# Moving the last projection store and the last context store across the block boundaries of the SP queue, and the first context loads into the last attention trip

A Trainium2 kernel in raw Bass, reviewed for correctness before it was run.

## The reference

~~~python
import numpy as np
import jax
import jax.numpy as jnp
def _softmax(x, axis=-1):
    return jax.nn.softmax(x, axis=axis)
def _gelu(x):
    return jax.nn.gelu(x, approximate=True)
def _silu(x):
    return jax.nn.silu(x)
def _sigmoid(x):
    return jax.nn.sigmoid(x)
def _layernorm(x, axis=-1, eps=1e-05):
    m = jnp.mean(x, axis=axis, keepdims=True)
    v = jnp.var(x, axis=axis, keepdims=True)
    return (x - m) / jnp.sqrt(v + eps)
def _scatter_add(tgt, idx, src, axis=0):
    return tgt.at[idx].add(src)
def _segment_sum(src, seg, n):
    return jax.ops.segment_sum(src, seg, n)
kernel_name = 'mk_vit_tower_d1_tok_img1024_r4_a5115e'
def setup_inputs(seed: int=0):
    np.random.seed(seed)
    _w = jnp.asarray
    def _rec_inputs():
        import jax
        import jax.numpy as jnp
        _rk = jax.random.key(seed)
        x = -0.00016672 + 0.999947 * jax.random.normal(jax.random.fold_in(_rk, 1), (64, 3, 96, 96), jnp.float32)
        return x
    x = _rec_inputs()
    def _L0_tok_setup():
        import jax, jax.numpy as jnp
        import numpy as np
        IMG = 96
        P = 16
        C = 3
        D = 256
        B = 64
        key = jax.random.key(seed)
        kx, kw, kb = jax.random.split(key, 3)
        fan_in = C * P * P
        bound = 1.0 / np.sqrt(fan_in)
        x = jax.random.normal(kx, (B, C, IMG, IMG), dtype=jnp.float32)
        W = jax.random.uniform(kw, (D, fan_in), dtype=jnp.float32, minval=-bound, maxval=bound)
        b = jax.random.uniform(kb, (D,), dtype=jnp.float32, minval=-bound, maxval=bound)
        return {'x': x, 'W': W, 'b': b}
    _L0_tok_all = _L0_tok_setup()
    _L0_tok_in = {k: v for k, v in _L0_tok_all.items() if k in ('W', 'b')}
    del _L0_tok_all
    def _L0_attn_setup():
        import jax, jax.numpy as jnp
        import numpy as np
        LN_EPS = 1e-05
        NUM_HEAD = 16
        key = jax.random.key(seed)
        ks = jax.random.split(key, 10)
        B, S, E = (2, 512, 256)
        sc = 0.02
        return {'x': jax.random.normal(ks[0], (B, S, E), jnp.float32), 'wq': jax.random.normal(ks[1], (E, E), jnp.float32) * sc, 'bq': jax.random.normal(ks[2], (E,), jnp.float32) * sc, 'wk': jax.random.normal(ks[3], (E, E), jnp.float32) * sc, 'bk': jax.random.normal(ks[4], (E,), jnp.float32) * sc, 'wv': jax.random.normal(ks[5], (E, E), jnp.float32) * sc, 'bv': jax.random.normal(ks[6], (E,), jnp.float32) * sc, 'wo': jax.random.normal(ks[7], (E, E), jnp.float32) * sc, 'bo': jax.random.normal(ks[8], (E,), jnp.float32) * sc, 'gamma': jnp.ones((E,), jnp.float32), 'beta': jnp.zeros((E,), jnp.float32)}
    _L0_attn_all = _L0_attn_setup()
    _L0_attn_in = {k: v for k, v in _L0_attn_all.items() if k in ('wq', 'bq', 'wk', 'bk', 'wv', 'bv', 'wo', 'bo', 'gamma', 'beta')}
    del _L0_attn_all
    def _L0_ffn_setup():
        import jax, jax.numpy as jnp
        import numpy as np
        NUM_EXPERTS = 8
        EXPERT_CAPACITY = 2.0
        key = jax.random.key(seed)
        k1, k2, k3, k4 = jax.random.split(key, 4)
        B, T, C, H, E = (4, 1024, 256, 1024, NUM_EXPERTS)
        x = jax.random.normal(k1, (B, T, C), jnp.float32)
        gate_w = jax.random.normal(k2, (C, E), jnp.float32) * 0.02
        w1 = jax.random.normal(k3, (E, C, H), jnp.float32) * 0.02
        w2 = jax.random.normal(k4, (E, H, C), jnp.float32) * 0.02
        return {'x': x, 'gate_w': gate_w, 'w1': w1, 'w2': w2}
    _L0_ffn_all = _L0_ffn_setup()
    _L0_ffn_in = {k: v for k, v in _L0_ffn_all.items() if k in ('gate_w', 'w1', 'w2')}
    del _L0_ffn_all
    return {'x': x, 'L0_tok_W': _L0_tok_in['W'], 'L0_tok_b': _L0_tok_in['b'], 'L0_attn_wq': _L0_attn_in['wq'], 'L0_attn_bq': _L0_attn_in['bq'], 'L0_attn_wk': _L0_attn_in['wk'], 'L0_attn_bk': _L0_attn_in['bk'], 'L0_attn_wv': _L0_attn_in['wv'], 'L0_attn_bv': _L0_attn_in['bv'], 'L0_attn_wo': _L0_attn_in['wo'], 'L0_attn_bo': _L0_attn_in['bo'], 'L0_attn_gamma': _L0_attn_in['gamma'], 'L0_attn_beta': _L0_attn_in['beta'], 'L0_ffn_gate_w': _L0_ffn_in['gate_w'], 'L0_ffn_w1': _L0_ffn_in['w1'], 'L0_ffn_w2': _L0_ffn_in['w2']}
def reference(x, L0_tok_W, L0_tok_b, L0_attn_wq, L0_attn_bq, L0_attn_wk, L0_attn_bk, L0_attn_wv, L0_attn_bv, L0_attn_wo, L0_attn_bo, L0_attn_gamma, L0_attn_beta, L0_ffn_gate_w, L0_ffn_w1, L0_ffn_w2):
    import jax
    import jax.numpy as jnp
    def _L0_tok_ref(x, W, b):
        import jax, jax.numpy as jnp
        import numpy as np
        IMG = 96
        P = 16
        C = 3
        D = 256
        B = 64
        Bsz, Cc, H, Wd = x.shape
        gh, gw = (H // P, Wd // P)
        patches = x.reshape(Bsz, Cc, gh, P, gw, P).transpose(0, 2, 4, 1, 3, 5)
        patches = patches.reshape(Bsz, gh * gw, Cc * P * P)
        return jnp.einsum('bnf,df->bnd', patches, W) + b
    def _L0_attn_ref(x, wq, bq, wk, bk, wv, bv, wo, bo, gamma, beta):
        import jax, jax.numpy as jnp
        import numpy as np
        LN_EPS = 1e-05
        NUM_HEAD = 16
        B, S, E = x.shape
        H = NUM_HEAD
        D = E // H
        Q = x @ wq + bq
        K = x @ wk + bk
        V = x @ wv + bv
        Q = Q.reshape(B * H, S, D)
        K = K.reshape(B * H, S, D)
        V = V.reshape(B * H, S, D)
        scores = jnp.einsum('bqd,bkd->bqk', Q, K) / jnp.sqrt(jnp.float32(D))
        attn = jax.nn.softmax(scores, axis=-1)
        ctx = jnp.einsum('bqk,bkd->bqd', attn, V)
        ctx = ctx.reshape(B, S, E)
        out = ctx @ wo + bo
        out = out + x
        mu = jnp.mean(out, axis=-1, keepdims=True)
        var = jnp.var(out, axis=-1, keepdims=True)
        out = (out - mu) * jax.lax.rsqrt(var + LN_EPS) * gamma + beta
        return out
    def _L0_ffn_ref(x, gate_w, w1, w2):
        import jax, jax.numpy as jnp
        import numpy as np
        NUM_EXPERTS = 8
        EXPERT_CAPACITY = 2.0
        B, T, C = x.shape
        E = gate_w.shape[1]
        cap = int(EXPERT_CAPACITY * T / E)
        scores = jnp.einsum('BTC,CE->BTE', x, gate_w)
        probs = jax.nn.softmax(scores, axis=-1)
        probs_et = jnp.transpose(probs, (0, 2, 1))
        top_p, top_idx = jax.lax.top_k(probs_et, cap)
        xin = jnp.take_along_axis(x[:, None, :, :], top_idx[..., None], axis=2)
        h = jax.nn.gelu(jnp.einsum('BElC,ECH->BElH', xin, w1), approximate=False)
        y = jnp.einsum('BElH,EHC->BElC', h, w2)
        y = y * top_p[..., None]
        b_idx = jnp.arange(B)[:, None, None]
        out = jnp.zeros((B, T, C), x.dtype).at[b_idx, top_idx].add(y)
        return out
    h = _L0_tok_ref(x, L0_tok_W, L0_tok_b)
    h = h + _L0_attn_ref(_layernorm(h, axis=-1), L0_attn_wq, L0_attn_bq, L0_attn_wk, L0_attn_bk, L0_attn_wv, L0_attn_bv, L0_attn_wo, L0_attn_bo, L0_attn_gamma, L0_attn_beta)
    h = h + _L0_ffn_ref(_layernorm(h, axis=-1), L0_ffn_gate_w, L0_ffn_w1, L0_ffn_w2)
    return h
_drawn_inputs = setup_inputs
def setup_inputs(seed=0):
    import zlib
    import numpy as np
    out = dict(_drawn_inputs(seed))
    spreads = {'L0_attn_gamma': (1.0, 0.2), 'L0_attn_beta': (0.0, 0.1)}
    factors = {'L0_attn_wq': 8.0,
     'L0_attn_bq': 8.0,
     'L0_attn_wk': 8.0,
     'L0_attn_bk': 8.0,
     'L0_attn_wv': 5.237,
     'L0_attn_bv': 8.0,
     'L0_attn_wo': 5.009,
     'L0_attn_bo': 4.436,
     'L0_ffn_gate_w': 3.791,
     'L0_ffn_w1': 3.341,
     'L0_ffn_w2': 3.267}
    for name, (base, spread) in spreads.items():
        noise = np.random.default_rng([zlib.crc32(name.encode()), seed]).standard_normal(out[name].shape)
        drawn = base * np.exp(spread * noise) if base else spread * noise
        out[name] = jnp.asarray(drawn.astype(out[name].dtype))
    for name, factor in factors.items():
        out[name] = (out[name] * factor).astype(out[name].dtype)
    return out
~~~

## The kernel before

This version passed the check below.

Parts that the change does not touch are left out, as marked.

~~~python
from contextlib import ExitStack
import numpy as np
import concourse.bass as bass
from concourse import mybir
F32 = mybir.dt.float32
F32R = mybir.dt.float32r
PARTS = ((0, 0), (0, 1), (1, 0))
ALU = mybir.AluOpType
ACT = mybir.ActivationFunctionType
AX = mybir.AxisListType.X
P = 128
B, C, IMG, PATCH = 64, 3, 96, 16
G = IMG // PATCH
N = G * G
D = 256
KD = D // P
KF = C * PATCH * PATCH // P
HEADS, HD = 16, 16
E, CAP = 8, 2 * N // 8
HID = 1024
KH = HID // P
UB = 6
UT = UB * N
NU = -(-B // UB)
LASTB = B - (NU - 1) * UB
TT = 3 * N
T = NU * UT
SLOTS = B * CAP
PSLOTS = NU * UB * CAP
TS = 3 * CAP
LN_EPS = 1e-5
M_ID = 0
M_BLK = M_ID + P
M_I36 = M_BLK + TT
M_LOW = M_I36 + N
M_IOTA = M_LOW + N
M_M8 = M_IOTA + TS
M_A3 = M_M8 + 8
M_END = M_A3 + 3
AB = 8
AU = B // AB
AI = HEADS // 2
CST = 2 * 16
# ... lines 44 to 66 left out
def build(nc, x, tok_w, tok_b, wq, bq, wk, bk, wv, bv, wo, bo, gamma, beta, gate_w, w1, w2, masks, out):
    def dram(name, shape):
        return nc.dram_tensor(name, shape, F32).ap()
# ... lines 70 to 79 left out
    with top:
        def sem(name):
            return top.enter_context(nc.semaphore(name))
        def sb(ctx, name, shape):
            return ctx.enter_context(nc.sbuf_tensor(name, shape, F32))
        def sbr(ctx, name, shape):
            return ctx.enter_context(nc.sbuf_tensor(name, shape, F32R))
        def parts(ctx, name, shape):
            return [sbr(ctx, name + "_hi", shape), sbr(ctx, name + "_lo", shape)]
        def psum(ctx, name):
            return ctx.enter_context(nc.psum_tensor(name, [P, 512], F32))
# ... lines 91 to 101 left out
        s_parted = sem("waits_parted")
        def part_waits(eng):
            eng.sem_inc(s_parted, 1)
        bv_bc, bo_bc, ga_bc, be_bc = (rowb[:, k, :] for k in range(4))
# ... lines 106 to 108 left out
        WTS = 14
# ... lines 110 to 118 left out
        s_x1T, s_x1Tc = sem("x1T_done"), sem("x1T_copied")
        s_qk, s_qkc, s_v, s_vc = sem("qk_done"), sem("qk_copied"), sem("v_done"), sem("v_copied")
        s_qkst, s_vst = sem("qk_stored"), sem("v_stored")
        s_wTl, s_pTl, s_x1Tl = sem("wT_low"), sem("patches_low"), sem("x1T_low")
        s_bq4, s_wp = sem("bq_scaled"), sem("weights_permuted")
        cs = [sb(top, f"cs{k}", [P, AB, AI, HD]) for k in range(2)]
        cN = [sb(top, f"cN{k}", [TT, 2, D]) for k in range(2)]
        s_c_in = [sem("ctx_in0"), sem("ctx_in1")]
        stage = ExitStack()
        qs = sb(stage, "qs", [P, KD, UT])
        ks = sb(stage, "ks", [P, KD, UT])
        vs = sb(stage, "vs", [TT, 2, D])
        qst = [sb(stage, f"qst{k}", [P, HEADS, N]) for k in range(2)]
        kst = [sb(stage, f"kst{k}", [P, HEADS, N]) for k in range(2)]
        vb = [sb(stage, f"vb{k}", [TT, 3, HEADS, 3, HD + 1]) for k in range(2)]
        Qc = [sb(stage, f"Qc{k}", [P, HEADS * N]) for k in range(2)]
        Kbd0 = sb(stage, "Kbd0", [P, HEADS, AB, N])
        Kc = sb(stage, "Kc", [P, HEADS * N])
        SC, PT, PV = bank[0:4], bank[6:8], bank[4:6]
# ... lines 138 to 141 left out
        s_S, s_red, s_sub, s_exp = sem("scores_done"), sem("max_done"), sem("max_subtracted"), sem("exp_done")
        s_T, s_Tc, s_PV, s_rc, s_ctx = sem("probs_turned"), sem("probsT_copied"), sem("PV_done"), sem("rec_done"), sem("ctx_done")
        s_cst = [sem("ctx_stored0"), sem("ctx_stored1")]
        def load_qk(sp, i, par):
            for dst, src in ((qst, q_load), (kst, k_load)):
                sp.dma_start(dst[par][:].rearrange("p j t -> p (j t)"), src[bass.ds(i * P, P), :]).then_inc(s_q_in[par], 16)
        def load_v(sp, i, par):
            for s in range(AB):
                t0 = (i * AB + s) * N
                src = v_flat[bass.ds(t0 * D, N * D)].rearrange("(g k d) -> k g d", k=N, d=HD)
                r0 = s % 3 * N
                sp.dma_start(vb[par][r0:r0 + N, s // 3, :, s % 3, 0:HD], src).then_inc(s_v_in[par], 16)
        def order(dve, i, par, uses):
            dve.wait_ge(s_q_in[par], uses * 2 * 16)
            dve.wait_ge(s_Kbd, i * 4)
            nc.vector.tensor_copy(Kc[:].rearrange("p (t j) -> p t j", j=HEADS),
                                  kst[par][:].rearrange("p j t -> p t j")).then_inc(s_Kc, 1)
            if not (isinstance(i, int) and i < 2):
                dve.wait_ge(s_S, (i - 1) * AI)
            nc.vector.tensor_copy(Qc[par][:].rearrange("p (t j) -> p t j", j=HEADS),
                                  qst[par][:].rearrange("p j t -> p t j")).then_inc(s_Qc, 1)
        def block_keys(Kbd, quarters=range(4)):
            mask = mk[:, M_M8:M_M8 + AB].unsqueeze(1).unsqueeze(3).to_broadcast([P, 4, AB, N])
            kg = Kc[:].rearrange("p (g k) -> p g k", k=N)
            for q in quarters:
                nc.gpsimd.tensor_tensor(Kbd[:, 4 * q:4 * q + 4], mask,
                                        kg[:, 4 * q:4 * q + 4, :].unsqueeze(2).to_broadcast([P, 4, AB, N]),
                                        ALU.mult).then_inc(s_Kbd, 1)
        def load_contexts(sp, i, par):
            src = c_d[bass.ds(i * UT, UT), :].rearrange("(u t) e -> t u e", u=2)
            sp.dma_start(cN[par][:], src).then_inc(s_c_in[par], 16)
        with ExitStack() as ctx, nc.allow_non_contiguous_dma(reason="bias columns"):
            XP = C * UB * G
            xraw = [sb(ctx, f"xraw{k}", [XP, PATCH * IMG]) for k in range(2)]
            xr = sb(ctx, "xr", [XP, G, PATCH * PATCH])
            wnat = sb(ctx, "wnat", [P, KD, C * PATCH * PATCH])
            wT = parts(ctx, "wT", [P, KF, D])
            wq_s, wk_s, wv_s = (sb(ctx, n, [P, KD, D]) for n in ("wq_s", "wk_s", "wv_s"))
            wq_p, wk_p, wv_p = (parts(ctx, n, [P, KD, D]) for n in ("wq_p", "wk_p", "wv_p"))
            pT = parts(ctx, "pT", [P, KF, UT])
            hTs = sb(ctx, "hTs", [P, KD, UT])
            x1s = sb(ctx, "x1s", [TT, 2, D])
            x1Ts = parts(ctx, "x1Ts", [P, KD, UT])
            st = sb(ctx, "st", [TT, 2, 6])
            mv = sb(ctx, "mv", [TT, 2, 2])
            rs = sb(ctx, "rs", [TT, 2])
            ve = sb(ctx, "ve", [TT, 2])
            def patch_block(q, gg):
                src = bank[q][:, gg * 2 * XP:(gg + 1) * 2 * XP].rearrange("p (f c r) -> p f c r", f=2, c=C)
                dst = [t[:].rearrange("p (c f) (r g) -> p g f c r", c=C, g=G)[:, 2 * q + gg] for t in pT]
                return src, dst
            hT_ps, h_ps, x1T_ps, q_ps, k_ps, v_ps = bank[3], bank[4], bank[5], bank[6], bank[7], bank[5]
            with nc.Block() as block:
                @block.sync
                def _(sp):
                    def load_x(i, par):
                        nb = LASTB if isinstance(i, int) and i == NU - 1 else UB
                        for c in range(C):
                            src = x[bass.ds(i * UB, nb), c, :, :].rearrange("b (g r) w -> b g (r w)", g=G)
                            sp.dma_start(xraw[par][c * UB * G:c * UB * G + nb * G, :], src).then_inc(s_x[par], 16)
                    sp.dma_start(wnat[:], tok_w.rearrange("(h p) f -> p h f", p=P)).then_inc(s_const, 16)
                    sp.dma_start(mk[:], masks).then_inc(s_const, 16)
                    load_x(0, 0)
                    load_x(1, 1)
                    sp.dma_start(colb[:, 0, :], tok_b.rearrange("(h p) -> p h", p=P)).then_inc(s_wts, 16)
                    for k, v in ((1, bq), (2, bk)):
                        for h in range(KD):
                            src = v.rearrange("(j h d o) -> h d j o", h=KD, d=HD // KD, o=1)[h]
                            sp.dma_start(colb[:, k, h:h + 1], src).then_inc(s_wts, 16)
                    for k, v in enumerate((bv, bo, gamma, beta)):
                        sp.dma_start(rowb[:, k, :], v.partition_broadcast(TT)).then_inc(s_wts, 16)
                    for dst, v in ((wq_s, wq), (wk_s, wk), (wv_s, wv), (wo_s, wo), (gate_s, gate_w)):
                        sp.dma_start(dst[:], v.rearrange("(k p) n -> p k n", p=P)).then_inc(s_wts, 16)
                    def store(j):
                        sp.wait_ge(s_vc, j + 1)
                        sp.wait_ge(s_qkc, j * 4 + 4)
                        part_waits(sp)
                        sp.dma_start(v_d[bass.ds(j * UT, UT), :].rearrange("(u t) e -> t u e", u=2), vs[:]).then_inc(s_vst, 16)
                        for dst, src in ((q_store, qs), (k_store, ks)):
                            for h in range(KD):
                                sp.dma_start(dst[h][:, bass.ds(j * UB, UB), :],
                                             src[:, h, :].rearrange("p (b t) -> p b t", t=N)).then_inc(s_qkst, 16)
                    def body(i, par, uses):
                        sp.wait_ge(s_xr, i + 1)
                        if not (isinstance(i, int) and i >= NU - 2):
                            load_x(i + 2, par)
                        if not (isinstance(i, int) and i == 0):
                            store(i - 1)
                        if isinstance(i, int) and i >= NU - 2:
                            k = i - (NU - 2)
                            sp.wait_ge(s_qkst, 64 * 3)
                            sp.wait_ge(s_vst, 16 * 3)
                            sp.wait_ge(s_one, 2)
                            load_qk(sp, k, k)
                            load_v(sp, k, k)
                    over_units(sp, body)
                    store(NU - 1)
                @block.gpsimd
                def _(pool):
                    nc.gpsimd.memset(nh[:], -0.5).then_inc(s_nh, 1)
                    for k in range(2):
                        nc.gpsimd.memset(vb[k][:], 0.0).then_inc(s_z, 1)
                    pool.wait_ge(s_nh, 1)
                    pool.wait_ge(s_wts, WTS * 16)
                    def body(i, par, uses):
                        pool.wait_ge(s_hve, i + 1)
                        nc.gpsimd.tensor_tensor(rs[:], ve[:], nh[:], ALU.pow).then_inc(s_hrs, 1)
                        pool.wait_ge(s_x1, i + 1)
                        nc.gpsimd.tensor_tensor(x1b[:, bass.ds(i * 2, 2), :], x1s[:], two(bo_bc), ALU.add).then_inc(s_x1b, 1)
                    over_units(pool, body)
                    pool.wait_ge(s_Kc, 1)
                    block_keys(Kbd0, (0, 1))
                @block.tensor
                def _(pe):
                    pe.wait_ge(s_const, 32)
                    for k in range(KF):
                        for h in range(KD):
                            last = nc.tensor.transpose(bank[k // 2][:, (k % 2) * D + h * P:(k % 2) * D + (h + 1) * P],
                                                       wnat[:, h, k * P:(k + 1) * P], ident)
                    last.then_inc(s_wTt, 1)
                    pe.wait_ge(s_wTl, 3)
                    def patches(i, par, uses):
                        pe.wait_ge(s_xr, i + 1)
                        pe.wait_ge(s_pTl, i * 3)
                        part_waits(pe)
                        for q in range(3):
                            for n in range(4):
# ... lines 269 to 271 left out
                    def turn_normed(j):
                        pe.wait_ge(s_x1, j + 1)
                        pe.wait_ge(s_vc, j)
                        for h in range(KD):
                            for u in range(2):
                                last = nc.tensor.transpose(x1T_ps[:, h * UT + u * TT:h * UT + (u + 1) * TT],
                                                           x1s[:, u, h * P:(h + 1) * P], ident[0:TT, 0:TT])
                        last.then_inc(s_x1T, 1)
                    def project(j):
# ... lines 281 to 289 left out
                        last.then_inc(s_v, 1)
                        pe.wait_ge(s_qkc, j * 4)
                        for w, ps in ((wq_p, q_ps), (wk_p, k_ps)):
                            for h in range(KD):
                                for k in range(KD):
                                    for a, b in PARTS:
                                        last = nc.tensor.matmul(ps[:, h * UT:(h + 1) * UT], w[a][:, k, h * P:(h + 1) * P],
                                                                x1Ts[b][:, k, :], start=(k == 0 and (a, b) == PARTS[0]),
                                                                stop=(k == KD - 1 and (a, b) == PARTS[-1]))
# ... lines 299 to 329 left out
                def _(act):
# ... lines 331 to 345 left out
                    def queries_keys(j):
                        act.wait_ge(s_qkst, j * 64)
                        for n, (dst, ps, scale) in enumerate(((qs, q_ps, HD ** -0.5), (ks, k_ps, 1.0))):
                            act.wait_ge(s_qk, j * 2 + n + 1)
                            for h in range(KD):
                                nc.scalar.activation(dst[:, h, :], ps[:, h * UT:(h + 1) * UT], ACT.Identity,
                                                     bias=colb[:, n + 1, h:h + 1], scale=scale).then_inc(s_qkc, 1)
                    def body(i, par, uses):
                        lag = not (isinstance(i, int) and i == 0)
# ... lines 355 to 371 left out
                def _(dve):
# ... lines 373 to 397 left out
                    for k in range(KD):
# ... lines 399 to 401 left out
                        for dst, src in views:
                            nc.vector.tensor_copy(dst[0], src).then_inc(s_wp, 1)
                            count += 1
                            dve.wait_ge(s_wp, count)
                            nc.vector.tensor_tensor(dst[1], src, dst[0], ALU.subtract).then_inc(s_wp, 1)
                            count += 1
                    dve.wait_ge(s_z, 2)
# ... lines 409 to 411 left out
                    def copy_values(j):
                        dve.wait_ge(s_v, j + 1)
                        dve.wait_ge(s_vst, j * 16)
                        nc.vector.tensor_tensor(vs[:], v_ps[0:TT, :].rearrange("p (u e) -> p u e", u=2), two(bv_bc),
                                                ALU.add).then_inc(s_vc, 1)
                    def body(i, par, uses):
                        if not last_unit(i):
# ... lines 419 to 424 left out
                        for u in range(2):
                            nc.vector.bn_stats(st[:, u, :], h_ps[0:TT, u * D:(u + 1) * D]).then_inc(s_hbn, 1)
                        nc.vector.tensor_tensor(hb[:, bass.ds(i * 2, 2), :], h_ps[0:TT, :].rearrange("p (u e) -> p u e", u=2),
                                                two(be_bc), ALU.add).then_inc(s_hb, 1)
                        dve.wait_ge(s_hbn, (i + 1) * 2)
                        part_waits(dve)
                        for u in range(2):
                            nc.vector.bn_aggr(mv[:, u, :], st[:, u, :]).then_inc(s_hag, 1)
# ... lines 433 to 440 left out
                                                           rs[:, u:u + 1], ALU.subtract, ALU.mult)
                        last.then_inc(s_x1, 1)
                    over_units(dve, body)
                    low_normed(NU - 1)
                    order(dve, 0, 0, 1)
                    dve.wait_ge(s_pTl, NU * 3)
                    dve.wait_ge(s_hTc, NU * 2)
                    copy_values(NU - 1)
                    dve.wait_ge(s_vc, NU)
                    for k in range(6):
                        fill = 1.0 if k in (4, 5) else 0.0
                        nc.vector.memset(bank[k][:], fill).then_inc(s_zb, 1)
        with ExitStack() as ctx:
            Kbd = [Kbd0, sb(ctx, "Kbd1", [P, HEADS, AB, N])]
            mx = [sb(ctx, f"mx{k}", [P, AB]) for k in range(4)]
            pr = [sb(ctx, f"probs{k}", [P, AB * N]) for k in range(4)]
            pT = [sb(ctx, f"probsT{k}", [TT, 3 * P]) for k in range(2)]
            rc = [sb(ctx, f"rc{k}", [P, AB]) for k in range(2)]
            pad = sb(ctx, "pad", [T - B * N, D])
            width = [TT, TT, (AB - 6) * N]
            def item(i, par, m):
                if m < AI:
                    return i, par, m
                return None if isinstance(i, int) and i == AU - 1 else (i + 1, 1 - par, m - AI)
            with nc.Block() as block:
                @block.sync
                def _(sp):
                    sp.wait_ge(s_pad, 1)
                    sp.dma_start(c_d[B * N:T, :], pad[:]).then_inc(s_cst[0], 16)
                    def body(i, par, uses):
                        if not (isinstance(i, int) and i >= AU - 2):
                            sp.wait_ge(s_Kc, i + 1)
                            sp.wait_ge(s_Qc, i + 1)
                            if isinstance(i, int) and i == 0:
                                sp.wait_ge(s_qkst, 64 * NU)
                                sp.wait_ge(s_vst, 16 * NU)
                            load_qk(sp, i + 2, par)
                        if not (isinstance(i, int) and i >= AU - 2):
                            sp.wait_ge(s_PV, (i + 1) * AI)
                            part_waits(sp)
                            load_v(sp, i + 2, par)
                        sp.wait_ge(s_ctx, (i + 1) * AI)
                        part_waits(sp)
                        for h in range(2):
                            sp.dma_start(c_view[h][:, bass.ds(i * AB * AI, AB * AI), :],
                                         cs[par][64 * h:64 * h + N].rearrange("p s m d -> p (s m) d")).then_inc(s_cst[par], 16)
                    over_units(sp, body, AU)
                    sp.wait_ge(s_cst[0], (AU // 2 - 1) * CST + 16)
                    sp.wait_ge(s_cst[1], (AU // 2 - 1) * CST)
                    load_contexts(sp, 0, 0)
                    load_contexts(sp, 1, 1)
                @block.gpsimd
                def _(pool):
                    nc.gpsimd.memset(pad[:], 0.0).then_inc(s_pad, 1)
                    block_keys(Kbd0, (2, 3))
                    def body(i, par, uses):
                        if not (isinstance(i, int) and i == AU - 1):
                            pool.wait_ge(s_Kc, i + 2)
                            pool.wait_ge(s_S, i * AI)
                            block_keys(Kbd[1 - par])
                    over_units(pool, body, AU)
                @block.vector
                def _(dve):
                    def find_max(i, par, m):
                        n, b = i * AI + m, m % 4
                        dve.wait_ge(s_S, n + 1)
                        nc.vector.tensor_reduce(mx[b][:], SC[b][:, 0:AB * N].rearrange("p (s k) -> p s k", k=N), AX,
                                                ALU.max).then_inc(s_red, 1)
                    def subtract_max(i, par, m):
                        n, b = i * AI + m, m % 4
                        dve.wait_ge(s_red, n + 1)
                        if not (isinstance(n, int) and n < 4):
                            dve.wait_ge(s_T, n - 3)
                        nc.vector.tensor_tensor(pr[b][:].rearrange("p (s k) -> p s k", k=N),
                                                SC[b][:, 0:AB * N].rearrange("p (s k) -> p s k", k=N),
                                                mx[b][:].unsqueeze(2).to_broadcast([P, AB, N]), ALU.subtract).then_inc(s_sub, 1)
                    def values_of(m):
                        return PV[m % 2][:, 0:AB * (HD + 1)].rearrange("p (s d) -> p s d", d=HD + 1)
                    def invert_sums(i, par, m):
                        dve.wait_ge(s_PV, i * AI + m + 1)
                        nc.vector.reciprocal(rc[m % 2][:], values_of(m)[:, :, HD]).then_inc(s_rc, 1)
                    def context(i, par, m, uses):
                        dve.wait_ge(s_rc, i * AI + m + 1)
                        if m == 0:
                            dve.wait_ge(s_cst[par], (uses - 1) * CST + 16 * (1 - par))
                        nc.vector.tensor_tensor(cs[par][:, :, m], values_of(m)[:, :, 0:HD],
                                                rc[m % 2][:].unsqueeze(2).to_broadcast([P, AB, HD]), ALU.mult).then_inc(s_ctx, 1)
                    def body(i, par, uses):
                        for m in range(AI):
                            nxt2 = item(i, par, m + 2)
                            before = (i, par, m - 1) if m > 0 else (i - 1, 1 - par, AI - 1)
                            if isinstance(i, int) and i == 0 and m == 0:
                                before = None
# ... lines 534 to 539 left out
                            if before:
                                context(*before, uses)
                            if m == 0 and not (isinstance(i, int) and i == AU - 1):
                                order(dve, i + 1, 1 - par, uses + par)
                    find_max(0, 0, 0)
                    find_max(0, 0, 1)
                    subtract_max(0, 0, 0)
                    subtract_max(0, 0, 1)
                    over_units(dve, body, AU)
                    invert_sums(AU - 1, (AU - 1) % 2, AI - 1)
                    context(AU - 1, (AU - 1) % 2, AI - 1, AU // 2)
                @block.scalar
                def _(act):
                    def exponent(i, par, m):
                        act.wait_ge(s_sub, i * AI + m + 1)
                        nc.scalar.activation(pr[m % 4][:], pr[m % 4][:], ACT.Exp).then_inc(s_exp, 1)
                    def copy_turned(i, par, m):
# ... lines 557 to 573 left out
                def _(pe):
# ... lines 575 to 596 left out
                    def values(i, par, m):
                        n, b = i * AI + m, m % 2
                        pe.wait_ge(s_Tc, n + 1)
                        if not (isinstance(n, int) and n < 2):
                            pe.wait_ge(s_ctx, n - 1)
                        for h in range(2):
                            for c in range(3):
# ... lines 604 to 609 left out
                    def body(i, par, uses):
                        for m in range(AI):
# ... lines 612 to 616 left out
                            if m == 0:
                                pe.wait_ge(s_v_in[par], uses * AB * 16)
                            values(i, par, m)
                    scores(0, 0, 0)
# ... lines 621 to 628 left out
        S = {n: sem(n) for n in names}
# ... lines 630 to 637 left out
        QW = KD * HID // 4
# ... lines 639 to 652 left out
        with ExitStack() as ctx:
            cT = [sb(ctx, f"cT{k}", [P, KD, UT]) for k in range(2)]
            n1 = sb(ctx, "n1", [TT, 2, D])
            x2 = [sb(ctx, f"x2_{k}", [TT, 2, D]) for k in range(2)]
            x2T = sb(ctx, "x2T", [P, KD, UT])
            stA, stB = sb(ctx, "stA", [TT, 2, 6]), sb(ctx, "stB", [TT, 2, 6])
            mvA, mvB = sb(ctx, "mvA", [TT, 2, 2]), sb(ctx, "mvB", [TT, 2, 2])
# ... lines 660 to 664 left out
            gr = sb(ctx, "gr", [TT, 2])
            ge = sb(ctx, "ge", [TT, 2, E])
            pr = [sb(ctx, f"pr{k}", [TT, 2, E]) for k in range(2)]
            X = sb(ctx, "X", [TT, 2, E, N])
            gt, eq = (ctx.enter_context(nc.sbuf_tensor(n, [TT, 2, E, N], BF16)) for n in ("gt", "eq"))
            lowb = ctx.enter_context(nc.sbuf_tensor("lowb", [TT, E, N], BF16))
            rank = sb(ctx, "rank", [TT, 2, E])
            Sm = sb(ctx, "Sm", [TT, 2, E, TS])
            SP = sb(ctx, "SP", [TT, 2, E, TS])
            SPTs = sb(ctx, "SPTs", [TT, 2, 2 * TT])
            o_ps, x2T_ps, cT_ps, B_ps, xin_ps, spt_ps = bank[0], bank[1], bank[2], bank[3:5], bank[5:7], bank[7]
            g_ps = spt_ps[0:TT, 4 * TT:4 * TT + 2 * E]
            def stages(i):
                return [not isinstance(i, int) or 0 <= i - k < NU for k in range(3)]
            def over_stages(eng, body, between=None):
                over_units(eng, body)
                if between:
                    between()
                body(NU, NU % 2, NU // 2 + 1)
                body(NU + 1, (NU + 1) % 2, (NU + 1) // 2 + 1)
            with nc.Block() as block:
                def halves(ap):
                    return ap.rearrange("p (u e) -> p u e", u=2)
                @block.sync
                def _(sp):
                    sp.dma_start(w1s[:], w1[0].rearrange("(k p) n -> p k n", p=P)).then_inc(s_w1, 16)
                    sp.dma_start(w2s[:], w2[0].rearrange("(k p) n -> p k n", p=P)).then_inc(s_w2, 16)
                    sp.wait_ge(s_cst[0], AU // 2 * CST + 16)
                    sp.wait_ge(s_cst[1], AU // 2 * CST)
                    def body(i, par, uses):
                        if not (isinstance(i, int) and i >= NU - 2):
                            sp.wait_ge(S["c_turned"], i + 1)
                            load_contexts(sp, i + 2, par)
                    over_units(sp, body)
                    sp.wait_ge(S["SPT_stored"], NU * 16)
                @block.gpsimd
                def _(pool):
                    i36 = mk[0:TT, M_I36:M_I36 + N].unsqueeze(1).to_broadcast([TT, E, N])
                    def norms(i):
                        pool.wait_ge(S["r_ve"], i + 1)
                        nc.gpsimd.tensor_tensor(rsA[:], veA[:], nh[:], ALU.pow).then_inc(S["r_rs"], 1)
                        pool.wait_ge(S["h2_ve"], i + 1)
                        pool.wait_ge(S["x2_done"], i)
                        nc.gpsimd.tensor_tensor(rsB[:], veB[:], nh[:], ALU.pow).then_inc(S["h2_rs"], 1)
                    def spreadable(j, par):
                        pool.wait_ge(S["p_done"], j + 1)
                        pool.wait_ge(S["Bp_done"], j * 2)
                        for u in range(2):
                            nc.gpsimd.tensor_tensor(X[:, u], pr[par][:, u, :].unsqueeze(2).to_broadcast([TT, E, N]), i36,
                                                    ALU.mult).then_inc(S["X_done"], 1)
                    def weighted_slots(j, par):
                        pool.wait_ge(S["SPT_done"], j)
                        for u in range(2):
                            pool.wait_ge(S["S_done"], j * 2 + u + 1)
                            nc.gpsimd.tensor_tensor(SP[:, u], Sm[:, u], pr[par][:, u, :].unsqueeze(2).to_broadcast([TT, E, TS]),
# ... lines 720 to 730 left out
                def _(dve):
                    def stats(i, src, st, mv, ve, name, between=lambda step: None):
                        for u in range(2):
                            nc.vector.bn_stats(st[:, u, :], src[:, u, :]).then_inc(S[name + "_bn"], 1)
                        between(1)
                        dve.wait_ge(S[name + "_bn"], (i + 1) * 2)
                        part_waits(dve)
                        for u in range(2):
                            nc.vector.bn_aggr(mv[:, u, :], st[:, u, :]).then_inc(S[name + "_ag"], 1)
# ... lines 740 to 742 left out
                    def residual(i):
                        dve.wait_ge(S["o_done"], (i + 1) * 2)
                        r = halves(o_ps[0:TT, :])
                        part_waits(dve)
                        stats(i, r, stA, mvA, veA, "r")
                        for u in range(2):
                            nc.vector.scalar_tensor_tensor(out=n1[:, u, :], in0=r[:, u, :], scalar=mvA[:, u, 0:1], in1=ga_bc,
                                                           op0=ALU.subtract, op1=ALU.mult).then_inc(S["n1_done"], 1)
                    def stream(i, between):
# ... lines 752 to 758 left out
                        dve.wait_ge(S["h2_done"], (i + 1) * 2)
                        part_waits(dve)
                        stats(i, hb[:, bass.ds(i * 2, 2), :], stB, mvB, veB, "h2", between)
                    def shift(i):
# ... lines 763 to 780 left out
                    def gate_probs(j, par):
# ... lines 782 to 784 left out
                        nc.vector.tensor_tensor(pr[par][:], ge[:], gr[:].unsqueeze(2).to_broadcast([TT, 2, E]),
                                                ALU.mult).then_inc(S["p_done"], 1)
                    def compare(j, par, u, op, dst, done):
                        dve.wait_ge(S["Bp_done"], j * 2 + u + 1)
                        nc.vector.tensor_tensor(dst[:, u], B_ps[u][0:TT, 0:E * N].rearrange("p (e t) -> p e t", e=E),
# ... lines 790 to 845 left out
                def _(act):
# ... lines 847 to 857 left out
                    def gathered(j):
# ... lines 859 to 869 left out
                        act.wait_ge(S["SPT_copied"], j + 1)
                        part_waits(act)
                        act.dma_start(spt_d[bass.ds(j * 2, 2)].rearrange("u p n -> p u n"), SPTs[:]).then_inc(S["SPT_stored"], 16)
                    def copy_context(i, par):
                        act.wait_ge(S["c_turned"], i + 1)
# ... lines 875 to 897 left out
                def _(pe):
# ... lines 899 to 939 left out
                    def turn_slots(j):
                        pe.wait_ge(S["SP_done"], j * 2 + 2)
                        pe.wait_ge(S["SPT_copied"], j)
                        pe.wait_ge(S["g_sub"], min(j + 2, NU) if isinstance(j, int) else j + 2)
                        for u in range(2):
                            for q in range(2):
# ... lines 946 to 980 left out
        HS = SLOTS // 2
        with ExitStack() as ctx:
# ... lines 983 to 986 left out
            with nc.Block() as block:
# ... lines 988 to 995 left out
                def _(sp):
                    with sp.Fori(1, E) as e:
                        sp.wait_ge(s_w1l, e * 4)
                        sp.dma_start(w1s[:], w1[bass.ds(e, 1)].rearrange("o (k p) n -> p (o k) n", p=P)).then_inc(s_w1, 16)
                        sp.wait_ge(s_w2l, e * KH)
                        sp.dma_start(w2s[:], w2[bass.ds(e, 1)].rearrange("o (k p) n -> p (o k) n", p=P)).then_inc(s_w2, 16)
                @block.tensor
                def _(pe):
# ... lines 1004 to 1059 left out
                def _(dve):
                    def split_tokens(e):
# ... lines 1062 to 1064 left out
                        dve.wait_ge(s_l1, e * 16)
                        nc.vector.tensor_copy(part(0), src).then_inc(s_xh, 1)
                        dve.wait_ge(s_xh, e + 1)
                        nc.vector.tensor_tensor(part(1), src, part(0), ALU.subtract).then_inc(s_xl, 1)
                    def part_of(k, i):
                        return hp[k][:, i // 2, i % 2 * HS:(i % 2 + 1) * HS]
# ... lines 1071 to 1092 left out
        with ExitStack() as ctx:
# ... lines 1094 to 1097 left out
            YT, CB = (bank[0:2], bank[2:4]), bank[4:6]
            with nc.Block() as block:
                @block.sync
                def _(sp):
                    def load(i, par):
                        sp.dma_start(spt[par][:], spt_d[bass.ds(i * 2, 2)].rearrange("u p n -> p u n")).then_inc(s_spt[par], 16)
                    load(0, 0)
                    load(1, 1)
                    rows = out.rearrange("b n e -> (b n) e")
                    def body(i, par, uses):
# ... lines 1108 to 1116 left out
                        else:
                            sp.dma_start(rows[bass.ds(i * UT, UT), :].rearrange("(u t) e -> t u e", u=2), os_[par][:]).then_inc(s_ost[par], 16)
                    over_units(sp, body)
                    sp.wait_ge(s_ost[0], (NU + 1) // 2 * 16 + 16)
# ... lines 1121 to 1158 left out
                def _(dve):
# ... lines 1160 to 1168 left out
                    def body(i, par, uses):
# ... lines 1170 to 1173 left out
                        nc.vector.tensor_tensor(os_[par][:], CB[par][0:TT, :].rearrange("p (u e) -> p u e", u=2),
                                                hb[:, bass.ds(i * 2, 2), :], ALU.add).then_inc(s_out, 1)
                    over_units(dve, body)
_INS = ['x', 'L0_tok_W', 'L0_tok_b', 'L0_attn_wq', 'L0_attn_bq', 'L0_attn_wk', 'L0_attn_bk', 'L0_attn_wv', 'L0_attn_bv',
        'L0_attn_wo', 'L0_attn_bo', 'L0_attn_gamma', 'L0_attn_beta', 'L0_ffn_gate_w', 'L0_ffn_w1', 'L0_ffn_w2']
def kernel(**inputs):
# ... lines 1180 to 1183 left out
    for name in _INS:
        a = np.ascontiguousarray(inputs[name])
        arrays[f"in_{name}"] = a
        args.append(nc.dram_tensor(f"in_{name}", a.shape, mybir.dt.from_np(a.dtype), kind="ExternalInput").ap())
    arrays["in_masks"] = shape_masks()
    args.append(nc.dram_tensor("in_masks", arrays["in_masks"].shape, F32, kind="ExternalInput").ap())
    args.append(nc.dram_tensor("out_0", (B, N, D), F32, kind="ExternalOutput").ap())
# ... lines 1191 to 1194 left out
~~~

## The change

The change takes the SP engine's closing transfers off the tails of the projection and attention blocks. The last unit's Q, K and V store is issued at the head of the attention block, and the last attention unit's context store at the head of the next block, behind the first expert's weight loads. The first two context loads are issued in the last attention trip as soon as attention units 0 and 1 are in DRAM. Both stores become shared helpers, so neither block has to end with SP waiting for its last result.

~~~diff
--- before.py
+++ after.py
@@ -169,8 +169,23 @@
                                         ALU.mult).then_inc(s_Kbd, 1)
         def load_contexts(sp, i, par):
             src = c_d[bass.ds(i * UT, UT), :].rearrange("(u t) e -> t u e", u=2)
             sp.dma_start(cN[par][:], src).then_inc(s_c_in[par], 16)
+        def store_projected(sp, j):
+            sp.wait_ge(s_vc, j + 1)
+            sp.wait_ge(s_qkc, j * 4 + 4)
+            part_waits(sp)
+            sp.dma_start(v_d[bass.ds(j * UT, UT), :].rearrange("(u t) e -> t u e", u=2), vs[:]).then_inc(s_vst, 16)
+            for dst, src in ((q_store, qs), (k_store, ks)):
+                for h in range(KD):
+                    sp.dma_start(dst[h][:, bass.ds(j * UB, UB), :],
+                                 src[:, h, :].rearrange("p (b t) -> p b t", t=N)).then_inc(s_qkst, 16)
+        def store_contexts(sp, i, par):
+            sp.wait_ge(s_ctx, (i + 1) * AI)
+            part_waits(sp)
+            for h in range(2):
+                sp.dma_start(c_view[h][:, bass.ds(i * AB * AI, AB * AI), :],
+                             cs[par][64 * h:64 * h + N].rearrange("p s m d -> p (s m) d")).then_inc(s_cst[par], 16)
         with ExitStack() as ctx, nc.allow_non_contiguous_dma(reason="bias columns"):
             XP = C * UB * G
             xraw = [sb(ctx, f"xraw{k}", [XP, PATCH * IMG]) for k in range(2)]
             xr = sb(ctx, "xr", [XP, G, PATCH * PATCH])
@@ -211,32 +226,22 @@
                     for k, v in enumerate((bv, bo, gamma, beta)):
                         sp.dma_start(rowb[:, k, :], v.partition_broadcast(TT)).then_inc(s_wts, 16)
                     for dst, v in ((wq_s, wq), (wk_s, wk), (wv_s, wv), (wo_s, wo), (gate_s, gate_w)):
                         sp.dma_start(dst[:], v.rearrange("(k p) n -> p k n", p=P)).then_inc(s_wts, 16)
-                    def store(j):
-                        sp.wait_ge(s_vc, j + 1)
-                        sp.wait_ge(s_qkc, j * 4 + 4)
-                        part_waits(sp)
-                        sp.dma_start(v_d[bass.ds(j * UT, UT), :].rearrange("(u t) e -> t u e", u=2), vs[:]).then_inc(s_vst, 16)
-                        for dst, src in ((q_store, qs), (k_store, ks)):
-                            for h in range(KD):
-                                sp.dma_start(dst[h][:, bass.ds(j * UB, UB), :],
-                                             src[:, h, :].rearrange("p (b t) -> p b t", t=N)).then_inc(s_qkst, 16)
                     def body(i, par, uses):
                         sp.wait_ge(s_xr, i + 1)
                         if not (isinstance(i, int) and i >= NU - 2):
                             load_x(i + 2, par)
                         if not (isinstance(i, int) and i == 0):
-                            store(i - 1)
+                            store_projected(sp, i - 1)
                         if isinstance(i, int) and i >= NU - 2:
                             k = i - (NU - 2)
                             sp.wait_ge(s_qkst, 64 * 3)
                             sp.wait_ge(s_vst, 16 * 3)
                             sp.wait_ge(s_one, 2)
                             load_qk(sp, k, k)
                             load_v(sp, k, k)
                     over_units(sp, body)
-                    store(NU - 1)
                 @block.gpsimd
                 def _(pool):
                     nc.gpsimd.memset(nh[:], -0.5).then_inc(s_nh, 1)
                     for k in range(2):
@@ -464,8 +469,9 @@
                 return None if isinstance(i, int) and i == AU - 1 else (i + 1, 1 - par, m - AI)
             with nc.Block() as block:
                 @block.sync
                 def _(sp):
+                    store_projected(sp, NU - 1)
                     sp.wait_ge(s_pad, 1)
                     sp.dma_start(c_d[B * N:T, :], pad[:]).then_inc(s_cst[0], 16)
                     def body(i, par, uses):
                         if not (isinstance(i, int) and i >= AU - 2):
@@ -478,18 +484,16 @@
                         if not (isinstance(i, int) and i >= AU - 2):
                             sp.wait_ge(s_PV, (i + 1) * AI)
                             part_waits(sp)
                             load_v(sp, i + 2, par)
-                        sp.wait_ge(s_ctx, (i + 1) * AI)
-                        part_waits(sp)
-                        for h in range(2):
-                            sp.dma_start(c_view[h][:, bass.ds(i * AB * AI, AB * AI), :],
-                                         cs[par][64 * h:64 * h + N].rearrange("p s m d -> p (s m) d")).then_inc(s_cst[par], 16)
+                        if isinstance(i, int) and i == AU - 1:
+                            sp.wait_ge(s_cst[0], CST + 16)
+                            sp.wait_ge(s_cst[1], CST)
+                            load_contexts(sp, 0, 0)
+                            load_contexts(sp, 1, 1)
+                        else:
+                            store_contexts(sp, i, par)
                     over_units(sp, body, AU)
-                    sp.wait_ge(s_cst[0], (AU // 2 - 1) * CST + 16)
-                    sp.wait_ge(s_cst[1], (AU // 2 - 1) * CST)
-                    load_contexts(sp, 0, 0)
-                    load_contexts(sp, 1, 1)
                 @block.gpsimd
                 def _(pool):
                     nc.gpsimd.memset(pad[:], 0.0).then_inc(s_pad, 1)
                     block_keys(Kbd0, (2, 3))
@@ -688,8 +692,9 @@
                 @block.sync
                 def _(sp):
                     sp.dma_start(w1s[:], w1[0].rearrange("(k p) n -> p k n", p=P)).then_inc(s_w1, 16)
                     sp.dma_start(w2s[:], w2[0].rearrange("(k p) n -> p k n", p=P)).then_inc(s_w2, 16)
+                    store_contexts(sp, AU - 1, (AU - 1) % 2)
                     sp.wait_ge(s_cst[0], AU // 2 * CST + 16)
                     sp.wait_ge(s_cst[1], AU // 2 * CST)
                     def body(i, par, uses):
                         if not (isinstance(i, int) and i >= NU - 2):
~~~

## The check

The check is the build for the chip, then a run in the instruction-level simulator with its race detector on. The run must end, and the outputs must be finite and agree with the reference within bounds. The ways it can end:

A. it passes
B. a data race: two accesses to the same memory (SBUF, PSUM or DRAM) that nothing orders, a PSUM bank conflict among them
C. a semaphore race: a wait that different increments can meet, or an increment or clear that is not ordered with a wait and can change what the wait sees
D. deadlock or hang: instructions wait on each other for ever, whether the build finds the cycle, the simulator stops, or the run times out
E. NaN or inf turns up in an output or on the way
F. wrong values: finite, but they differ from the reference by more than the check allows
G. a read of memory that was never written or still holds another tile's data, or an access out of bounds
H. the build refuses the kernel: no space, an operand or instruction that the hardware rules do not allow, or a check of the builder such as low-precision accumulation
I. the chip stops the program with an error

## The review, before the run

The constants are NU = 11, AU = 8, AI = 8, UB = 6, AB = 8, N = 36 and CST = 32.

**Context loads with lower waits.** This is the riskiest edit. `load_contexts(sp, 0, 0)` and `(1, 1)` read `c_d` rows 0 to 431, which are images 0 to 11. An attention unit stores 8 images, so only units 0 and 1 feed these rows. On `s_cst[0]` the pad gives 16 and unit 0 gives 2 × 16, so `CST + 16` = 48 covers both. On `s_cst[1]` unit 1 gives 32, so `CST` is right.

**Whether later increments can meet these waits.** DVE waits `s_cst[par]` for `(uses - 1) * CST + 16 * (1 - par)` before it rewrites `cs[par]`. The store of unit i+2 waits on the `s_ctx` increments that follow that wait. Stores of one parity are therefore serial: unit 2 cannot be issued before the count reaches 48, nor unit 3 before 32.

When SP reaches i = 7 it has passed `s_ctx >= 56` in unit 6's store. That implies DVE saw `s_cst[0] >= 112` and `s_cst[1] >= 64`. Units 0 and 1 are complete through that chain as well. Stores 5 and 6 may still be in flight, but they write images 40 to 55, disjoint from the rows read. Waits below the known count already occur in the passing version (`s_qkst` for `64 * 3`).

**Last projection store.** It reads `qs`, `ks` and `vs`. These belong to `stage`, which also holds `vb`, `Qc` and `Kbd0`, so it is open throughout attention. No attention engine writes them. The waits `s_vc >= 11` and `s_qkc >= 44` are met by block 1 alone. Inside block 1, `queries_keys(10)` needs `s_qkst >= 640` and `copy_values(10)` needs `s_vst >= 160`. Stores 0 to 9 supply both, the last from body(10), so no cycle arises.

In attention, `load_qk(sp, 2, 0)` still waits for `64 * NU` and `16 * NU`, now issued earlier in the same SP stream. The prefetched units 0 and 1 read images 0 to 15, while this store writes images 60 to 65. The `stage` memory is reused only after those waits.

**Leaving `allow_non_contiguous_dma`.** The moved store is now built outside that context. The V store ends in a contiguous `e` of 256. For Q and K the store's last dimension is `t`. `load_qk` reads rows as `p (j t)` outside that context too, which indicates that `t` has step 1 in DRAM. No new refusal is expected.

**Last context store.** `cs` and `cN` are in `top`, so they outlive the block. Unit 7 uses par 1, as `(AU - 1) % 2` says. `s_ctx >= 64` is reached by block 2's DVE. The following waits are 144 = 16 + 4 × 32 and 128 = 4 × 32, and the increments match. Nothing visible writes `cs` afterwards. DVE's wait for `context(7, 1, 0)` is 96, which does not include the moved store, so there is no deadlock.

**Weight loads into reused space.** This place deserves the least trust. SP no longer waits for `s_ctx >= 64` before leaving attention, yet `w1s` and `w2s` are loaded first in the next block and may lie over freed attention buffers. Safety rests on the block exit joining all engines. The passing version seems to rely on that already. The last block's SP issues `load(0, 0)` into fresh buffers with no wait, while its previous SP loop ended at `s_w2l >= 56`, before expert 7 finished. The join therefore closes this.

**Other checks.**
- `cN` has no user in attention, so the earlier loads overwrite nothing live.
- The `i == AU - 1` case needs a static index. Existing code already depends on this for `i >= AU - 2`.
- The pad store is only delayed behind the projection store. DVE's wait for 16 is still met.
- The helpers' closure names are not rebound in the visible code before the later calls.
- Arithmetic, shapes and PSUM use are unchanged.

Chances: A 0.92, B 0.03, C 0.015, D 0.01, E 0.003, F 0.005, G 0.005, H 0.01, I 0.002.

Forecast: A

## The result

The version passed the check.

## Which parts matter

Each of these was run through the same check:

- the change without its part at lines 215 to 223 (from `def store(j):`) of the kernel before: passed the check
- the change without its part at lines 482 to 692 (from `sp.wait_ge(s_ctx, (i + 1) * AI)`) of the kernel before: passed the check

## Why

Every transfer that moved still waits for its producer, and every count it feeds still reaches the number waited for. Here NU = 11, AU = 8, AI = 8, CST = 32.

**Last projection store.** Each projection unit adds 4 × 16 = 64 to `s_qkst` and 16 to `s_vst`. Before its loads for attention unit 2, SP's attention `body(0)` waits for `sp.wait_ge(s_qkst, 64 * NU)`, which is 704, and 176 on `s_vst`. Ten units give 640 and 160. The eleventh now comes from `store_projected(sp, NU - 1)`, the first statement of the same SP program, so it stands before those waits. Its own waits, `s_vc >= 11` and `s_qkc >= 44`, are met by the projection block's engines. Its sources `qs`, `ks` and `vs` live in `stage`, as do `qst`, `kst`, `vb`, `Qc`, `Kbd0` and `Kc`, which attention uses.

Placed after `over_units(sp, body, AU)`, the store would stand behind a wait for 704 that only it could complete, and SP would stop at 640 (not run).

**Early context loads.** Contexts 0 and 1 are rows 0 to 431, images 0 to 11, written by attention units 0 and 1. The pad store and unit 0 bring `s_cst[0]` to 16 + 32 = 48, and unit 1 brings `s_cst[1]` to 32. Those are the new waits.

They cannot be met by the wrong stores. DVE waits for `(uses - 1) * CST + 16 * (1 - par)` before it rewrites `cs[par]`, so stores of one parity go one after another. Unit 6's store needs `s_ctx >= 56`. By then DVE had passed 112 on `s_cst[0]` and 64 on `s_cst[1]`, so units 0 and 1 had landed. Stores 5 and 6 may be in flight, but they write images 40 to 55.

**Last context store.** `store_contexts(sp, AU - 1, (AU - 1) % 2)` uses parity 1 and waits for `s_ctx >= 64`. The next lines wait for 144 (16 + 4 × 32) and 128 (4 × 32). The three earlier parity-1 stores give 96, and this one gives the last 32. It stands before the wait it feeds. Below that wait, or with 128 demanded in trip 7 of attention, SP would hold itself for ever (not run).

`cs` and `cN` are allocated in `top`, so they outlive the attention block.

**Weight loads behind a shorter attention tail.** SP used to wait for the last context before leaving attention. Now it starts `w1s` and `w2s` loads without that wait. The race detector raised nothing. Either the block boundary joins the engines or those buffers overlie nothing still in use. The placement and the join are not printed.

**The two partial runs.** Restoring the part at lines 215 to 223 only brings back a local `def store(j)` that nothing calls, so that pass says nothing about ordering. Restoring the part at lines 482 to 692 brings back the old attention tail, and the pass shows that the projection move stands by itself. No run has the context move without the projection move, and none shows whether the change saves time.

## On a chip

The pass is for one simulated run, and no chip run is shown. The DMA page of the Trainium skill says that DMAs sharing a semaphore are all known to have landed only at the full count; by the code, 48, 32, 144 and 128 are each the full sum of the transfers they stand for. Whether the earlier starts gain time on a chip rests on nothing shown.

## The review in hindsight

The forecast was right. The deciding step was to take the lowered waits as sums, `CST + 16` as the pad plus unit 0 and `CST` as unit 1, and then to ask whether later stores could supply those counts. The chain through DVE's wait on `s_cst[par]` and SP's wait on `s_ctx` closed that. The check of 144 and 128 against the moved store, with the store placed before the wait, ruled out a hang.

One step is stated more firmly than its support. On the weight loads the review ends "The join therefore closes this". It infers the join from another block whose SP also loads into fresh buffers without a wait. That precedent depends on the addresses of `spt`, which are not printed, so it makes a join likely but does not prove one. The pass agrees with the conclusion without telling a join from buffers that do not overlap. Calling this the place that deserves the least trust was sound.

## What to carry to other kernels

When a transfer moves to another block on the same queue, check that it stands before every wait on that queue that its own increments must satisfy, that nothing it waits for stands behind such a wait on another engine, and recount the sum from zero. When a wait is lowered, list which transfers make up the new count, then find what keeps later transfers on that semaphore from supplying it; the DMA page of the Trainium skill warns that transfers sharing a semaphore can fill each other's count. When a wait at the end of a block goes away, ask what else it was ordering, such as the next block's loads into reused memory.
